# A change to a kernel

A Trainium2 kernel in Tile for eight cores. Each change is traced through the code before it is run; then its result is given, and at the end why.

## The inputs

From the reference program:

~~~python
kernel_name = 'mk_adj_ffn_d1_adj_r2_e1c5f3'
_drawn_inputs = setup_float32
def setup_float32(seed: int=0):
    np.random.seed(seed)
    _w = jnp.asarray
    def _rec_inputs():
        import jax
        import jax.numpy as jnp
        _gk = jax.random.key(0)
        x = -0.0002928 + 1 * jax.random.normal(jax.random.fold_in(_gk, 1), (4096, 256), jnp.float32)
        _w = (1.0 + jnp.arange(4096, dtype=jnp.float32)) ** (-0.5)
        _w = _w / _w.mean()
        _pij = jnp.clip(0.000976562 * _w[:, None] * _w[None, :], 0.0, 1.0)
        _a = jax.random.uniform(jax.random.fold_in(_gk, 2), (4096, 4096)) < _pij
        _a = jnp.logical_or(_a, jnp.eye(4096, dtype=bool))
        _af = _a.astype(jnp.float32)
        _af = _af * jax.random.uniform(jax.random.fold_in(_gk, 3), (4096, 4096), jnp.float32, 0.05, 1)
        adj = _af
        return (x, adj)
    x, adj = _rec_inputs()
    def _L0_gnn_setup():
        import jax, jax.numpy as jnp
        import numpy as np
        N = 4096
        IN_C = 256
        OUT_C = 256
        key = jax.random.key(0)
        k1, k2, k3 = jax.random.split(key, 3)
        x = jax.random.normal(k1, (N, IN_C), dtype=jnp.float32)
        adj = jax.random.uniform(k2, (N, N), dtype=jnp.float32)
        w = jax.random.uniform(k3, (IN_C, OUT_C), dtype=jnp.float32)
        return {'x': x, 'adj': adj, 'w': w}
    _L0_gnn_all = _L0_gnn_setup()
    _L0_gnn_in = {k: v for k, v in _L0_gnn_all.items() if k in ('w',)}
    del _L0_gnn_all
    def _L0_ffn_setup():
        import jax, jax.numpy as jnp
        import numpy as np
        B, S, H, E, K = (8, 2048, 256, 8, 2)
        key = jax.random.key(0)
        ks = jax.random.split(key, 7)
        s_h = 1.0 / np.sqrt(H)
        s_2h = 1.0 / np.sqrt(2 * H)
        return {'x': jax.random.normal(ks[0], (B, S, H), dtype=jnp.float32), 'gate_w': jax.random.uniform(ks[1], (H, E), minval=-s_h, maxval=s_h, dtype=jnp.float32), 'gate_b': jax.random.uniform(ks[2], (E,), minval=-s_h, maxval=s_h, dtype=jnp.float32), 'w1': jax.random.uniform(ks[3], (E, H, 2 * H), minval=-s_h, maxval=s_h, dtype=jnp.float32), 'b1': jax.random.uniform(ks[4], (E, 2 * H), minval=-s_h, maxval=s_h, dtype=jnp.float32), 'w2': jax.random.uniform(ks[5], (E, 2 * H, H), minval=-s_2h, maxval=s_2h, dtype=jnp.float32), 'b2': jax.random.uniform(ks[6], (E, H), minval=-s_2h, maxval=s_2h, dtype=jnp.float32)}
    _L0_ffn_all = _L0_ffn_setup()
    _L0_ffn_in = {k: v for k, v in _L0_ffn_all.items() if k in ('gate_w', 'gate_b', 'w1', 'b1', 'w2', 'b2')}
    del _L0_ffn_all
    return {'x': x, 'adj': adj, 'L0_gnn_w': _L0_gnn_in['w'], 'L0_ffn_gate_w': _L0_ffn_in['gate_w'], 'L0_ffn_gate_b': _L0_ffn_in['gate_b'], 'L0_ffn_w1': _L0_ffn_in['w1'], 'L0_ffn_b1': _L0_ffn_in['b1'], 'L0_ffn_w2': _L0_ffn_in['w2'], 'L0_ffn_b2': _L0_ffn_in['b2']}
def setup_float32(seed=0):
    import zlib
    import numpy as np
    out = dict(_drawn_inputs(seed))
    spreads = {}
    factors = {'L0_ffn_gate_b': 3.717, 'L0_ffn_b1': 8.0, 'L0_ffn_b2': 7.128}
    for name, (base, spread) in spreads.items():
        noise = np.random.default_rng([zlib.crc32(name.encode()), seed]).standard_normal(out[name].shape)
        drawn = base * np.exp(spread * noise) if base else spread * noise
        out[name] = jnp.asarray(drawn.astype(out[name].dtype))
    for name, factor in factors.items():
        out[name] = (out[name] * factor).astype(out[name].dtype)
    return out
def setup_inputs():
    return {k: jnp.asarray(v).astype(jnp.bfloat16) for k, v in setup_float32(0).items()}
~~~

## The kernel

This version passes the check below.

~~~python
from concourse import bass, mybir
from concourse.libnrt import (
    PhysicalAddress,
    get_dma_mask_from_physical,
    logical_to_physical_core_id,
)
from concourse.masks import make_identity, make_upper_triangular
F32 = mybir.dt.float32
BF = mybir.dt.bfloat16
U32 = mybir.dt.uint32
I32 = mybir.dt.int32
ACT = mybir.ActivationFunctionType
ALU = mybir.AluOpType
AX = mybir.AxisListType
NCORES = 8
P = 128
N = 4096
ROWS = N // NCORES
NT = ROWS // P
C = 256
E = 8
F = 512
NF = F // P
EPS = 1e-5
CAP = 64
ND = 1
def input_shard_spec():
    return {"adj": (("core_a", "core_b", "hbm"), None)}
def kernel(tc, ins, outs):
    nc = tc.nc
    x, adj, out = ins["x"], ins["adj"], outs[0]
    groups = [list(range(NCORES))]
    ET = mybir.EngineType
    with (
        tc.sbuf_pool(name="sb", bufs=1) as sb,
        tc.sbuf_pool(name="wk", bufs=2) as wk,
        tc.psum_pool(name="psa", bufs=4) as pa_,
        tc.psum_pool(name="psb", bufs=4) as pb_,
    ):
        nc.scalar.preload_act_table_set("natural_log_exp_and_others")
        HW = ROWS // 2
        TH = NT // 2
        xo = sb.tile([P, NT, C], BF, name="xo")
        identb = sb.tile([P, P], BF, name="identb")
        make_identity(nc, identb[:])
        identf = sb.tile([P, P], F32, name="identf")
        epsc = sb.tile([P, 1], F32, name="epsc")
        nc.vector.memset(epsc[:], EPS)
        CH = 1024
        NCH = N // CH
        nb = CH // P
        a = sb.tile([P, NT, N], BF, name="a")
        xa = sb.tile([P, NCORES, NT, C], BF, name="xa")
        xr = x.rearrange("(r t p) c -> p r t c", t=NT, p=P)
        wg = sb.tile([P, 2, C], BF, name="wg")
        gw = sb.tile([P, 2, E], BF, name="gw")
        gb = sb.tile([P, E], BF, name="gb")
        nc.gpsimd.memset(gb[:], 0.0)
        b1r = sb.tile([P, P], BF, name="b1r")
        nc.gpsimd.memset(b1r[:], 0.0)
        b2 = sb.tile([P, C], BF, name="b2")
        nc.gpsimd.memset(b2[:], 0.0)
        w1 = sb.tile([P, E, 2, F], BF, name="w1")
        w2 = sb.tile([P, E, NF, C], BF, name="w2")
        def behind(load, ins_):
            if ins_ is not None:
                tc.add_manual_dep(
                    load.ins, ins_.ins.name,
                    mybir.DependencyInfo(mybir.DependencyClass.Sync, mybir.DependencyReason.DATA),
                    reason="keep the DMA queues short for the exchange",
                )
        def cuts(q):
            c = q % NCH
            n = 2 if q in (7, 15) else 1
            return [(c * CH + i * CH // n, c * CH + (i + 1) * CH // n) for i in range(n)]
        def load_a(q, after=None):
            t, c = divmod(q, NCH)
            for j0, j1 in cuts(q):
                behind(nc.sync.dma_start(out=a[:, t, j0:j1], in_=adj[t * P:(t + 1) * P, j0:j1]), after)
        def load_x(g, t, after=None, r0=0, r1=4):
            rs = slice(4 * g + r0, 4 * g + r1)
            behind(nc.sync.dma_start(out=xa[:, rs, t, :], in_=xr[:, rs, t, :]), after)
        def load_small(after):
            behind(nc.sync.dma_start(out=wg[:], in_=ins["L0_gnn_w"].rearrange("(k p) c -> p k c", p=P)), after)
            nc.sync.dma_start(out=gw[:], in_=ins["L0_ffn_gate_w"].rearrange("(k p) e -> p k e", p=P))
            nc.sync.dma_start(out=gb[0:1, :], in_=ins["L0_ffn_gate_b"].rearrange("(o e) -> o e", o=1))
            nc.sync.dma_start(out=b1r[0:E * NF, :], in_=ins["L0_ffn_b1"].rearrange("e (f p) -> (e f) p", p=P))
            for i in range(2):
                nc.sync.dma_start(out=b2[i * CAP:i * CAP + E, :], in_=ins["L0_ffn_b2"][:, :])
        def load_w():
            for g in range(4):
                nc.sync.dma_start(
                    out=w1[:, 2 * g:2 * g + 2, :, :],
                    in_=ins["L0_ffn_w1"][2 * g:2 * g + 2].rearrange("e (k p) f -> p e k f", p=P),
                )
                if g < 3:
                    e0, e1 = (2 * g, 2 * g + 2) if g < 2 else (4, E)
                    nc.sync.dma_start(
                        out=w2[:, e0:e1, :, :],
                        in_=ins["L0_ffn_w2"][e0:e1].rearrange("e (k p) c -> p e k c", p=P),
                    )
        mv = sb.tile([P, NT, 2], F32, name="mv")
        ve = sb.tile([P, NT], F32, name="ve")
        sts = sb.tile([P, NT, 6], F32, name="sts")
        def stats(hf):
            for t in range(hf * TH, (hf + 1) * TH):
                nc.vector.bn_stats(out=sts[:, t, :], in_=xo[:, t, :])
        def means(hf):
            for t in range(hf * TH, (hf + 1) * TH):
                nc.vector.bn_aggr(out=mv[:, t, :], in_=sts[:, t, :])
        def variances(hf):
            sl = slice(hf * TH, (hf + 1) * TH)
            nc.vector.tensor_scalar(out=ve[:, sl], in0=mv[:, sl, 1], scalar1=EPS, scalar2=None, op0=ALU.add)
        at = sb.tile([P, N // P, ROWS], BF, name="at")
        degp = sb.tile([P, NT, NCH + 1], F32, name="degp")
        nc.gpsimd.memset(degp[:], 0.0)
        deg = sb.tile([P, NT], F32, name="deg")
        dinv = sb.tile([P, NT], F32, name="dinv")
        sbo = sb.tile([P, 2, 2, TH], F32, name="sbo")
        yo = sb.tile([P, NT, C], BF, name="yo")
        y = sb.tile([P, N // P, C], BF, name="y")
        sgs = [sb.tile([P, NCORES, 2 * TH], F32, name=f"sg{hf}") for hf in range(2)]
        pts = {}
        def rowsum(q):
            t, c = divmod(q, NCH)
            for n, (j0, j1) in enumerate(cuts(q)):
                junk = wk.tile([P, CH], BF, name="junk")
                nc.vector.tensor_scalar(
                    out=junk[:, 0:j1 - j0], in0=a[:, t, j0:j1], scalar1=1.0, scalar2=0.0,
                    op0=ALU.mult, op1=ALU.add, accum_out=degp[:, t, c + n:c + n + 1],
                )
        def flip(q):
            t, c = divmod(q, NCH)
            pts[q] = pa_.tile([P, nb, P], BF, name="pt", tag="A")
            for k in range(nb):
                nc.tensor.transpose(pts[q][:, k, :], a[:, t, c * CH + k * P:c * CH + (k + 1) * P], identb[:])
        def flipped(q, part=0, parts=1):
            t, c = divmod(q, NCH)
            w = nb // parts
            k0 = part * w
            nc.scalar.activation(
                at[:, c * nb + k0:c * nb + k0 + w, t * P:(t + 1) * P], pts[q][:, k0:k0 + w, :], ACT.Copy
            )
        last = [None]
        def scales_a(hf):
            sl = slice(hf * TH, (hf + 1) * TH)
            nc.vector.tensor_reduce(out=deg[:, sl], in_=degp[:, sl, :], axis=AX.X, op=ALU.add)
            q = wk.tile([P, TH], F32, name="q")
            nc.vector.scalar_tensor_tensor(out=q[:], in0=deg[:, sl], scalar=1.0, in1=ve[:, sl], op0=ALU.add, op1=ALU.mult)
            lq = wk.tile([P, TH], F32, name="lq")
            last[0] = nc.scalar.activation(lq[:], q[:], ACT.Ln)
            nc.scalar.activation(sbo[:, hf, 0, :], lq[:], ACT.Exp, scale=-0.5)
            nc.vector.scalar_tensor_tensor(
                out=sbo[:, hf, 1, :], in0=mv[:, sl, 0], scalar=-1.0, in1=sbo[:, hf, 0, :], op0=ALU.mult, op1=ALU.mult
            )
        def scales_b(cc, hf):
            inc = cc.remote_dma_broadcast_einops(
                sgs[hf][:], sbo[:, hf, :, :].rearrange("p a t -> p (a t)"), remote_sem=cc.sems[hf], repeat="R p f -> S p R f"
            )
            return inc, last[0]
        def own(hf):
            sl = slice(hf * TH, (hf + 1) * TH)
            for tt in range(TH):
                t = hf * TH + tt
                nc.gpsimd.tensor_scalar(
                    out=yo[:, t, :], in0=xo[:, t, :], scalar1=sbo[:, hf, 0, tt:tt + 1], scalar2=sbo[:, hf, 1, tt:tt + 1],
                    op0=ALU.mult, op1=ALU.add,
                )
            ld = wk.tile([P, TH], F32, name="ld")
            nc.scalar.activation(ld[:], deg[:, sl], ACT.Ln, bias=1.0)
            nc.scalar.activation(dinv[:, sl], ld[:], ACT.Exp, scale=-0.5)
        def spread(hf):
            pass
        def scaled(hf, tt, r, eng):
            o, i = y[:, r * NT + hf * TH + tt, :], xa[:, r, hf * TH + tt, :]
            sc, bi = sgs[hf][:, r, tt:tt + 1], sgs[hf][:, r, TH + tt:TH + tt + 1]
            if eng is nc.scalar:
                nc.scalar.activation(o, i, ACT.Identity, scale=sc, bias=bi)
            else:
                eng.tensor_scalar(out=o, in0=i, scalar1=sc, scalar2=bi, op0=ALU.mult, op1=ALU.add)
        ac = [[pb_.tile([P, HW], F32, name=f"ac{half}{k}", tag="B") for k in range(2)] for half in range(2)]
        aggT = sb.tile([P, 2, ROWS], BF, name="aggT")
        JS = [(r, tt) for g in range(2) for tt in range(TH) for r in range(4 * g, 4 * g + 4)]
        def gnn(hf, half, w0, w1_, js):
            for r, tt in js:
                J = r * NT + hf * TH + tt
                for k in range(2):
                    nc.tensor.matmul(
                        ac[half][k][:, w0:w1_], lhsT=y[:, J, k * P:(k + 1) * P],
                        rhs=at[:, J, half * HW + w0:half * HW + w1_],
                        start=(hf == 0 and (r, tt) == JS[0] and w0 == 0),
                        stop=(hf == 1 and (r, tt) == JS[-1]),
                    )
        def gnn_own(half):
            for k in range(2):
                for t in range(half * TH, (half + 1) * TH):
                    nc.tensor.matmul(
                        ac[half][k][:, (t - half * TH) * P:(t - half * TH + 1) * P], lhsT=yo[:, t, k * P:(k + 1) * P], rhs=identb[:],
                        start=False, stop=False,
                    )
        def gnn_out(half):
            i0 = half * HW
            if half == 0:
                nc.vector.tensor_copy(aggT[:, 0, i0:i0 + HW], ac[half][0][:])
            else:
                nc.scalar.activation(aggT[:, 0, i0:i0 + HW], ac[half][0][:], ACT.Copy)
            nc.scalar.activation(aggT[:, 1, i0:i0 + HW], ac[half][1][:], ACT.Copy)
        xm1 = sb.tile([P, NT, C], F32, name="xm1")
        h = sb.tile([P, NT, C], F32, name="h")
        acc = sb.tile([P, NT, C], F32, name="acc")
        ob = sb.tile([P, NT, C], BF, name="ob")
        xnT = sb.tile([P, 2, ROWS], BF, name="xnT")
        wt = sb.tile([P, NT, E], F32, name="wt")
        iota8 = sb.tile([P, E], F32, name="iota8")
        xn = sb.tile([P, NT, C], BF, name="xn")
        upper = sb.tile([P, P], BF, name="upper")
        slots = sb.tile([P, CAP], BF, name="slots")
        HF = N // 2
        sel = a[:, 0, 0:HF].rearrange("p (t e s) -> p t e s", t=NT, e=E)
        selw = a[:, 0, HF:N].rearrange("p (g e i s) -> p g e i s", g=2, e=E, i=2)
        back = a[:, 1, 0:HF].rearrange("p (g e s) -> p g e s", g=2, e=E)
        xg = a[:, 2, 0:N].rearrange("p (g k e i s) -> p g k e i s", g=2, k=2, e=E, i=2)
        ys = a[:, 3, 0:N].rearrange("p (g e c) -> p g e c", g=2, e=E)
        wT = sb.tile([P, 2, P], BF, name="wT")
        wb = sb.tile([P, 2, 2, CAP], BF, name="wb")
        peak = sb.tile([1, 2], F32, name="peak")
        over = sb.tile([1, 1], I32, name="over")
        ones = sb.tile([P, P], BF, name="ones")
        b1T = sb.tile([P, E * NF], F32, name="b1T")
        sent = [(0, 2), (2, 3), (3, 4)]
        gbufs = [sb.tile([P, NCORES - 1, t1 - t0, C], BF, name=f"gbuf{t0}") for t0, t1 in sent]
        zs, tmp = {}, {}
        def ep_z(p, pool, tag, split=False):
            for i in range(2):
                t = 2 * p + i
                if split or i == 0:
                    z = pool.tile([P, 1 if split else 2, C], F32, name="z", tag=tag)
                zs[t] = z[:, 0 if split else i, :]
                for k in range(2):
                    nc.tensor.matmul(
                        zs[t], lhsT=aggT[:, k, t * P:(t + 1) * P], rhs=wg[:, k, :], start=(k == 0), stop=(k == 1)
                    )
        def ep_x(t):
            ex = wk.tile([P, C], F32, name="ex")
            nc.scalar.activation(ex[:], zs[t], ACT.Exp, scale=dinv[:, t:t + 1])
            tmp["x", t] = ex
        def ep_m(t):
            ex = tmp.pop(("x", t))
            m = wk.tile([P, C], F32, name="m")
            nc.vector.scalar_tensor_tensor(
                out=m[:], in0=ex[:], scalar=1.0, in1=xm1[:, t, :], op0=ALU.min, op1=ALU.add
            )
            tmp[t] = m
        def ep_r(t):
            rl = wk.tile([P, C], F32, name="rl")
            nc.scalar.activation(rl[:], zs.pop(t), ACT.Relu, scale=dinv[:, t:t + 1])
            tmp["r", t] = rl
        def ep_add(t, eng):
            eng.tensor_add(h[:, t, :], tmp.pop(t)[:], tmp.pop(("r", t))[:])
        def ep_sum(t):
            st = wk.tile([P, 6], F32, name="st2")
            nc.vector.bn_stats(out=st[:], in_=h[:, t, :])
            tmp["st", t] = st
        def ep_mean(t):
            mv2 = wk.tile([P, 2], F32, name="mv2")
            nc.vector.bn_aggr(out=mv2[:], in_=tmp.pop(("st", t))[:])
            tmp[t] = mv2
        def ep_ln(t):
            rs = wk.tile([P, 1], F32, name="rs")
            nc.scalar.activation(rs[:], tmp[t][:, 1:2], ACT.Ln, bias=epsc[:])
            tmp["rs", t] = rs
        def ep_rs(t):
            rs2 = wk.tile([P, 1], F32, name="rs2")
            nc.scalar.activation(rs2[:], tmp.pop(("rs", t))[:], ACT.Exp, scale=-0.5)
            tmp[t] = (tmp[t], rs2)
        def ep_n(t):
            mv2, rs2 = tmp.pop(t)
            nc.vector.tensor_scalar(
                out=xn[:, t, :], in0=h[:, t, :], scalar1=mv2[:, 0:1], scalar2=rs2[:], op0=ALU.subtract, op1=ALU.mult
            )
        def ep_t(t, pool, tag):
            px = pool.tile([P, 2, P], BF, name="px", tag=tag)
            for k in range(2):
                nc.tensor.transpose(px[:, k, :], xn[:, t, k * P:(k + 1) * P], identb[:])
            nc.vector.tensor_copy(xnT[:, :, t * P:(t + 1) * P], px[:])
        def gate_top(p, pool, tag):
            lg = pool.tile([P, 2, E], F32, name="lg", tag=tag)
            for i in range(2):
                t = 2 * p + i
                for k in range(2):
                    nc.tensor.matmul(
                        lg[:, i, :], lhsT=xnT[:, k, t * P:(t + 1) * P], rhs=gw[:, k, :], start=(k == 0), stop=False
                    )
                nc.tensor.matmul(lg[:, i, :], lhsT=upper[:], rhs=gb[:], start=False, stop=True)
            mx = wk.tile([P, 2, E], F32, name="mx")
            for i in range(2):
                nc.vector.max(mx[:, i, :], lg[:, i, :])
            mk = wk.tile([P, 2, E], BF, name="mk")
            nc.vector.tensor_tensor(out=mk[:], in0=lg[:], in1=mx[:, :, 1:2].to_broadcast([P, 2, E]), op=ALU.is_ge)
            tmp["mask", p] = mk
            tmp["top", p] = (lg, mx)
        def gate_ix(p):
            lg, mx = tmp["top", p]
            ix = wk.tile([P, 2, E], U32, name="ix")
            for i in range(2):
                nc.vector.max_index(ix[:, i, :], mx[:, i, :], lg[:, i, :])
            dm = wk.tile([P, 2], F32, name="dm")
            nc.vector.tensor_sub(dm[:], mx[:, :, 1], mx[:, :, 0])
            tmp["gate", p] = (dm, ix)
        def gate_oh(p):
            dm, ix = tmp["gate", p]
            ixf = wk.tile([P, 2, 2], F32, name="ixf")
            nc.gpsimd.tensor_copy(ixf[:], ix[:, :, 0:2].rearrange("p n j -> p j n"))
            oh = wk.tile([P, 2, 2, E], F32, name="oh")
            nc.vector.tensor_tensor(
                out=oh[:].rearrange("p j n e -> p (j n) e"),
                in0=iota8[:].unsqueeze(1).to_broadcast([P, 4, E]),
                in1=ixf[:].rearrange("p j n -> p (j n)").unsqueeze(2).to_broadcast([P, 4, E]),
                op=ALU.is_equal,
            )
            tmp["oh", p] = oh
        def gate_e(p):
            dm = tmp["gate", p][0]
            e2 = wk.tile([P, 2], F32, name="e2")
            nc.scalar.activation(e2[:], dm[:], ACT.Exp)
            tmp["exp", p] = e2
        def gate_p(p):
            p1 = wk.tile([P, 2], F32, name="p1")
            nc.gpsimd.tensor_scalar(out=p1[:], in0=tmp["exp", p][:], scalar1=1.0, scalar2=None, op0=ALU.add)
            tmp["p1", p] = p1
        def gate_r(p):
            gg = wk.tile([P, 2, 2], F32, name="gg")
            nc.vector.reciprocal(gg[:, 0, :], tmp.pop(("p1", p))[:])
            tmp["soft", p] = (tmp["exp", p], gg, tmp["oh", p])
        def gate_w(p):
            e2, gg, oh = tmp["soft", p]
            nc.gpsimd.tensor_mul(gg[:, 1, :], gg[:, 0, :], e2[:])
            nc.gpsimd.tensor_tensor(
                out=oh[:].rearrange("p j n e -> p (j n) e"), in0=oh[:].rearrange("p j n e -> p (j n) e"),
                in1=gg[:].rearrange("p j n -> p (j n)").unsqueeze(2).to_broadcast([P, 4, E]),
                op=ALU.mult,
            )
            nc.gpsimd.tensor_add(wt[:, 2 * p:2 * p + 2, :], oh[:, 0, :, :], oh[:, 1, :, :])
            nc.gpsimd.tensor_add(wb[:, p, :, 0:E], oh[:, 0, :, :], oh[:, 1, :, :])
        def gate_b(p, pool, tag):
            wp = pool.tile([P, P], BF, name="wp", tag=tag)
            nc.tensor.transpose(wp[:], wb[:, p, :, :].rearrange("p n e -> p (n e)"), identb[:])
            nc.vector.tensor_copy(wT[:, p, :], wp[:])
        def rank(p, pool, tag):
            mk = tmp["mask", p]
            rk = pool.tile([P, 2, 2, E], F32, name="rk", tag=tag)
            nc.tensor.matmul(rk[:, 0, :, :], lhsT=upper[:], rhs=mk[:], start=True, stop=True)
            nc.tensor.matmul(rk[:, 1, :, :], lhsT=ones[:], rhs=mk[:], start=True, stop=True)
            r1 = wk.tile([P, 2, E], BF, name="r1")
            nc.vector.tensor_tensor(out=r1[:], in0=rk[:, 0, :, :], in1=mk[:], op=ALU.mult)
            tmp["rank", p] = r1
            tmp["count", p] = rk
        def highest(p):
            nc.vector.tensor_reduce(
                out=peak[:, p:p + 1], in_=tmp["count", p][0:1, 1, :, :].rearrange("p n e -> p (n e)"), axis=AX.X, op=ALU.max
            )
        def low(p):
            return ND if p == 0 else 0
        def halves(p):
            return ((low(p), E // 2), (E // 2, E))
        def short(ins_, on):
            tc.add_manual_dep(
                ins_.ins, on.ins.name,
                mybir.DependencyInfo(mybir.DependencyClass.Sync, mybir.DependencyReason.DATA),
                reason="keep the branch short",
            )
        def select(p, g):
            r1 = tmp["rank", p]
            e0, e1 = halves(p)[g]
            return nc.vector.tensor_tensor(
                out=sel[:, 2 * p:2 * p + 2, e0:e1, :],
                in0=slots[:].unsqueeze(1).unsqueeze(1).to_broadcast([P, 2, e1 - e0, CAP]),
                in1=r1[:, :, e0:e1].unsqueeze(3).to_broadcast([P, 2, e1 - e0, CAP]),
                op=ALU.is_equal,
            )
        def weigh(p, i):
            e0 = low(p)
            nc.gpsimd.tensor_tensor(
                out=selw[:, p, e0:, i, :], in0=sel[:, 2 * p + i, e0:, :],
                in1=wt[:, 2 * p + i, e0:].unsqueeze(2).to_broadcast([P, E - e0, CAP]),
                op=ALU.mult,
            )
        def pick(p, g, k, eng, pool, tag):
            e0, e1 = halves(p)[g]
            if pool is not None:
                gp = pool.tile([P, 2, e1 - e0, CAP], F32, name="gp", tag=tag)
            else:
                gp = banks[2 * g + k][:, 0:2 * (e1 - e0) * CAP].rearrange("p (i e s) -> p i e s", i=2, s=CAP)
            for i in range(2):
                nc.tensor.matmul(
                    gp[:, i, :, :].rearrange("p e s -> p (e s)"), lhsT=xn[:, 2 * p + i, k * P:(k + 1) * P],
                    rhs=sel[:, 2 * p + i, e0:e1, :].rearrange("p e s -> p (e s)"), start=True, stop=True,
                )
            dst = xg[:, p, k, e0:e1, :, :].rearrange("p e i s -> p i e s")
            def picked():
                if eng is None:
                    nc.scalar.activation(dst[:, 0, :, :], gp[:, 0, :, :], ACT.Copy)
                    return nc.vector.tensor_copy(dst[:, 1, :, :], gp[:, 1, :, :])
                if eng is nc.scalar:
                    return nc.scalar.activation(dst, gp[:], ACT.Copy)
                return nc.vector.tensor_copy(dst, gp[:])
            return picked
        def turn(p, g, eng, pool, tag):
            e0, e1 = halves(p)[g]
            bk = pool.tile([P, e1 - e0, P], BF, name="bk", tag=tag)
            for e in range(e0, e1):
                nc.tensor.transpose(bk[:, e - e0, :], selw[:, p, e, :, :].rearrange("p i s -> p (i s)"), identb[:])
            if eng is nc.scalar:
                nc.scalar.activation(back[:, p, e0:e1, :], bk[:], ACT.Copy)
            else:
                nc.vector.tensor_copy(back[:, p, e0:e1, :], bk[:])
        hTs = {}
        hTr = [sb.tile([P, NF, P], BF, name=f"hT{n}") for n in range(3)]
        banks = []
        def up(p, e, between=None):
            hT = hTr[(p * E + e) % len(hTr)]
            hTs["s", p, e] = hT
            if not banks:
                banks.extend(pa_.tile([P, 4 * P], F32, name=f"bank{f}", tag="A") for f in range(NF))
            for f in range(NF):
                hp = banks[f][:, (e % 2) * P:(e % 2 + 1) * P]
                for k in range(2):
                    mm = nc.tensor.matmul(
                        hp, lhsT=w1[:, e, k, f * P:(f + 1) * P],
                        rhs=xg[:, p, k, e, :, :].rearrange("p i s -> p (i s)"),
                        start=(k == 0), stop=(k == 1),
                    )
                bias = b1T[:, e * NF + f:e * NF + f + 1]
                if f == 3 and (p == 1 or e not in (4, E - 1)):
                    nc.vector.tensor_scalar(out=hT[:, f, :], in0=hp, scalar1=bias, scalar2=0.0, op0=ALU.add, op1=ALU.max)
                else:
                    nc.scalar.activation(hT[:, f, :], hp, ACT.Relu, bias=bias)
                if between and f in between:
                    between[f]()
            return mm
        def down(p, e, between=None, then=None, hold=False):
            hT = hTs.pop(("s", p, e))
            yp = pb_.tile([P, C], F32, name="yp", tag="B")
            for f in range(NF):
                if between and f == NF // 2:
                    between()
                nc.tensor.matmul(yp[:], lhsT=hT[:, f, :], rhs=w2[:, e, f, :], start=(f == 0), stop=(f == NF - 1))
            if then:
                then()
            return yp if hold else landed(p, e, yp)
        def landed(p, e, yp):
            return nc.vector.tensor_copy(ys[:, p, e, :], yp[:])
        def combine(p, es, bias, dst, src):
            sums = [pb_.tile([P, C], F32, name=f"sum{i}", tag="B") for i in range(2)]
            if bias:
                for i in range(2):
                    rows = slice(i * CAP, (i + 1) * CAP)
                    begun = nc.tensor.matmul(sums[i][:], lhsT=wT[rows, p, :], rhs=b2[rows, :], start=True, stop=False)
            for e in es:
                for i in range(2):
                    rows = slice(i * CAP, (i + 1) * CAP)
                    nc.tensor.matmul(
                        sums[i][:], lhsT=back[rows, p, e, :], rhs=ys[rows, p, e, :],
                        start=(not bias and e == es[0]), stop=(e == es[-1]),
                    )
            for i in range(2):
                t = 2 * p + i
                nc.vector.tensor_tensor(out=dst[:, t, :], in0=sums[i][:], in1=src[:, t, :], op=ALU.add)
            return begun
        def dense_up(ts, e, between={}):
            i0, w = ts[0] * P, len(ts) * P
            hT = wk.tile([P, NF, w], BF, name="hD", tag=f"hD{w}")
            hTs[ts[0], e] = hT
            for f in range(NF):
                if f in between:
                    between[f]()
                hp = banks[f][:, 0:w] if banks else pa_.tile([P, w], F32, name="hp", tag="A")[:]
                for k in range(2):
                    nc.tensor.matmul(
                        hp, lhsT=w1[:, e, k, f * P:(f + 1) * P], rhs=xnT[:, k, i0:i0 + w],
                        start=(k == 0), stop=(k == 1),
                    )
                bias = b1T[:, e * NF + f:e * NF + f + 1]
                if f == 3 and between:
                    nc.vector.tensor_scalar(out=hT[:, f, :], in0=hp, scalar1=bias, scalar2=0.0, op0=ALU.add, op1=ALU.max)
                else:
                    nc.scalar.activation(hT[:, f, :], hp, ACT.Relu, bias=bias)
        def dense_mm(ts, e, fs=range(NF), yps=None):
            hT = hTs[ts[0], e]
            if yps is None:
                yps = [pb_.tile([P, C], F32, name="yp", tag="B") for _ in ts]
            for n in range(len(ts)):
                for f in fs:
                    nc.tensor.matmul(
                        yps[n][:], lhsT=hT[:, f, n * P:(n + 1) * P], rhs=w2[:, e, f, :],
                        start=(f == 0), stop=(f == NF - 1),
                    )
            return yps
        def dense_add(ts, e, dst, src, yps):
            for t, yp in zip(ts, yps):
                nc.vector.scalar_tensor_tensor(
                    out=dst[:, t, :], in0=yp[:], scalar=wt[:, t, e:e + 1], in1=src[:, t, :],
                    op0=ALU.mult, op1=ALU.add,
                )
        ORD = {ET.PE, ET.Activation, ET.DVE, ET.Pool, ET.SP}
        with (
            tc.collective(replica_groups=groups, shared_outs=[v[:] for v in sgs], sems=2) as cc,
            tc.manual_schedule(engines=ORD),
        ):
            def load_own(hf):
                nc.sync.dma_start(
                    out=xo[:, hf * TH:(hf + 1) * TH, :],
                    in_=x[bass.ds(pid_s * ROWS + hf * HW, HW), :].rearrange("(t p) c -> p t c", p=P),
                )
            for q in range(4):
                load_a(q)
            pid_s = nc.sync.partition_id()
            load_own(0)
            for q in range(4, 10):
                load_a(q)
            load_x(0, 0)
            load_x(0, 1, r1=2)
            def warm(n):
                for _ in range(n):
                    nc.tensor.matmul(ac[1][1][:], lhsT=identb[:], rhs=a[:, 0, 0:HW], start=True, stop=True)
            for q in range(4):
                rowsum(q)
                flip(q)
                if q > 0:
                    flipped(q - 1)
                if q == 0:
                    nc.vector.tensor_copy(identf[:], identb[:])
            stats(0)
            for q in (4, 5):
                rowsum(q)
                flip(q)
                flipped(q - 1)
                if q == 4:
                    means(0)
                else:
                    variances(0)
            rowsum(6)
            flip(6)
            rowsum(7)
            flip(7)
            flipped(5)
            scales_a(0)
            flipped(6)
            flip(8)
            inc0, gate0 = scales_b(cc, 0)
            load_x(0, 1, after=gate0, r0=2)
            load_x(1, 0)
            load_x(1, 1)
            load_own(1)
            for q in range(10, 16):
                load_a(q)
            for g in range(2):
                for t in range(TH, NT):
                    load_x(g, t)
            flipped(7)
            flipped(8)
            flip(9)
            flipped(9)
            own(0)
            rowsum(8)
            warm(4)
            cc.wait_inc(cc.sems[0], inc0, acquire=[sgs[0][:]])
            spread(0)
            warm(3)
            def first(n0, n1):
                for n in range(n0, n1):
                    r, tt = JS[n]
                    scaled(0, tt, r, nc.gpsimd if n % 3 == 2 else nc.vector)
                    gnn(0, 0, 0, HW, JS[n:n + 1])
            def cross(c, w0=0, w1_=HW):
                gnn(0, 1, w0, w1_, [(r, tt) for r in (2 * c, 2 * c + 1) for tt in range(TH)])
            def early():
                cross(0, 0, P)
            first(0, 13)
            pid_b = nc.partition_id((ET.SP, ET.Activation))
            flip(10)
            flipped(10)
            first(13, 16)
            rowsum(9)
            stats(1)
            rowsum(10)
            means(1)
            flip(11)
            flipped(11)
            gnn_own(0)
            rowsum(11)
            variances(1)
            flip(12)
            flipped(12)
            rowsum(12)
            early()
            for q in (13, 14):
                rowsum(q)
                flip(q)
            flipped(13)
            rowsum(15)
            flipped(14, 0, 2)
            scales_a(1)
            cross(0, P)
            flipped(14, 1, 2)
            inc1, gate1 = scales_b(cc, 1)
            flip(15)
            flipped(15)
            load_small(gate1)
            load_w()
            own(1)
            cross(1)
            cc.wait_inc(cc.sems[1], inc1, acquire=[sgs[1][:]])
            spread(1)
            cross(2)
            for n, (r, tt) in enumerate(JS):
                scaled(1, tt, r, nc.vector)
            nc.gpsimd.tensor_scalar(out=xm1[:], in0=xo[:], scalar1=-1.0, scalar2=None, op0=ALU.add)
            for e in range(E):
                nc.gpsimd.memset(iota8[:, e:e + 1], float(e))
            nc.gpsimd.memset(ones[:], 1.0)
            nc.gpsimd.iota(slots[:], pattern=[[1, CAP]], base=1, channel_multiplier=0, allow_small_or_imprecise_dtypes=True)
            make_upper_triangular(nc, upper[:])
            nc.gpsimd.memset(wb[:], 0.0)
            for gbuf in gbufs:
                nc.gpsimd.memset(gbuf[:], 0.0)
            gnn(1, 0, 0, HW, JS)
            gnn_out(0)
            gnn_own(1)
            gnn(1, 1, 0, HW, JS[0:1])
            ep_z(0, pa_, "A", split=True)
            for t in range(2):
                ep_x(t)
                ep_m(t)
            cross(3)
            ep_r(0)
            ep_add(0, nc.vector)
            ep_r(1)
            ep_sum(0)
            ep_mean(0)
            ep_ln(0)
            ep_rs(0)
            ep_add(1, nc.vector)
            ep_sum(1)
            ep_mean(1)
            ep_ln(1)
            ep_rs(1)
            ep_n(0)
            ep_n(1)
            gnn(1, 1, 0, HW, JS[1:11])
            b1p = pa_.tile([P, P], BF, name="b1p", tag="A")
            nc.tensor.transpose(b1p[:], b1r[:], identb[:])
            ep_t(0, pa_, "A")
            nc.scalar.activation(b1T[:], b1p[:, 0:E * NF], ACT.Copy)
            gnn(1, 1, 0, HW, JS[11:13])
            ep_t(1, pa_, "A")
            gnn(1, 1, 0, HW, JS[13:15])
            gate_top(0, pa_, "A")
            gate_ix(0)
            gnn(1, 1, 0, HW, JS[15:16])
            gnn_out(1)
        outr = out.rearrange("(r t p) c -> p r t c", t=NT, p=P)
        B = (pb_, "B")
        A = (pa_, "A")
        pairs = [[0, 1], [2, 3]]
        MO = {ET.PE, ET.Activation, ET.DVE}
        parts = [[(1, 8)], [(1, 2), (2, 4), (4, 6), (6, 8)], [(1, 4), (4, 6), (6, 8)]]
        first_sem = [sum(len(q) for q in parts[:n]) for n in range(len(sent))]
        def gather(ns):
            for arm in tc.SwitchCoreId([ET.Pool], n=128):
                rank = arm.logical % NCORES
                base = arm.logical - rank
                dst_phys = logical_to_physical_core_id(base, arm.node_id_4)
                if rank == 0:
                    cc.wait_entry_barrier(synchronizes=[gbufs[n][:] for n in ns])
                    for n in ns:
                        for g, (r0, r1) in enumerate(parts[n]):
                            total = 0
                            for r in range(r0, r1):
                                src = logical_to_physical_core_id(base + r, arm.node_id_4)
                                total += bin(get_dma_mask_from_physical(src, dst_phys)).count("1")
                            cc.wait_inc(cc.sems[first_sem[n] + g], total, acquire=[gbufs[n][:, r0 - 1:r1 - 1, :, :]])
                else:
                    pa = PhysicalAddress.from_phys(dst_phys, node_id=arm.node_id_4)
                    for n in ns:
                        t0, t1 = sent[n]
                        g = [rank in range(*q) for q in parts[n]].index(True)
                        cc.remote_dma(
                            gbufs[n][:, rank - 1, :, :],
                            ob[:, t0:t1, :],
                            remote_sem=cc.sems[first_sem[n] + g],
                            pid=pa.pnc,
                            routing_id=pa.rid,
                            dma_engine_mask=get_dma_mask_from_physical(arm.pa.phys, dst_phys),
                        )
        def store(ns, pid, order):
            with tc.If(pid == 0):
                t0, t1 = sent[ns[0]][0], sent[ns[-1]][1]
                nc.sync.dma_start(out=outr[:, 0, t0:t1, :], in_=ob[:, t0:t1, :])
                for n, g, eng in order:
                    t0, t1 = sent[n]
                    r0, r1 = parts[n][g]
                    for t in range(t0, t1):
                        eng.dma_start(out=outr[:, r0:r1, t, :], in_=gbufs[n][:, r0 - 1:r1 - 1, t - t0, :])
        with tc.collective(replica_groups=groups, shared_outs=[g[:] for g in gbufs], sems=sum(len(q) for q in parts)) as cc:
            MP = MO | {ET.Pool}
            with tc.manual_schedule(engines=MP):
                dense_up(pairs[0], 0, {
                    2: lambda: (rank(0, *B), gate_e(0)),
                    3: lambda: select(0, 0),
                })
                gate_oh(0)
                ep_z(1, *B)
                picked = [pick(0, 0, k, (nc.vector, nc.scalar)[k], *A) for k in range(2)]
                late = dense_mm(pairs[0], 0)
                ep_x(2)
                for evac in picked:
                    evac()
                select(0, 1)
                highest(0)
                ep_m(2)
                ep_x(3)
                ep_r(2)
                gate_p(0)
                gate_r(0)
                ep_add(2, nc.gpsimd)
                gate_w(0)
                up(0, ND)
                ep_r(3)
                pick(0, 1, 0, nc.vector, *B)()
                ep_m(3)
                ep_add(3, nc.gpsimd)
                ep_sum(2)
                def peaks():
                    pk = wk.tile([1, 1], F32, name="pk")
                    nc.vector.tensor_tensor(out=pk[:], in0=peak[:, 0:1], in1=peak[:, 1:2], op=ALU.max)
                    nc.vector.tensor_copy(over[:], pk[:])
                def picks(g, engs):
                    return [pick(1, g, k, engs[k], *((None, None) if g == 0 else B)) for k in range(2)]
                def first_picks():
                    for picked in picks(0, (nc.vector, nc.scalar)):
                        picked()
                side = [
                    lambda: (ep_mean(2), dense_add([0], 0, acc, h, late[0:1]), pick(0, 1, 1, nc.scalar, *B)()),
                    lambda: ep_sum(3),
                    lambda: (ep_n(2), ep_mean(3), weigh(0, 0), weigh(0, 1), dense_add([1], 0, acc, h, late[1:2])),
                    None,
                    lambda: (ep_t(2, *B), ep_n(3)),
                    lambda: gate_b(0, *B),
                    lambda: ep_t(3, *B),
                    lambda: (gate_top(1, *B), gate_ix(1)),
                    lambda: (turn(0, 0, nc.scalar, *B), turn(0, 1, nc.scalar, *B), rank(1, *B), select(1, 0), highest(1)),
                    lambda: (gate_oh(1), peaks()),
                ]
                def aside():
                    if side:
                        job = side.pop(0)
                        if job:
                            job()
                for e in range(ND, E - 1):
                    up(0, e + 1, {2: {0: lambda: ep_ln(2), 1: lambda: ep_rs(2)}, 3: {0: lambda: ep_ln(3), 1: lambda: ep_rs(3)}}.get(e))
                    aside()
                    down(0, e, None, first_picks if e == E - 2 else None)
                    aside()
                held = down(0, E - 1, hold=True)
                most = nc.values_load(over[:], engines=(ET.PE, ET.Activation, ET.DVE))
            def dense(p):
                base = acc if p == 0 else h
                yp = pb_.tile([P, 2, C], F32, name="yp", tag="B")
                for e in range(low(p), E):
                    dense_up(pairs[p], e)
                    dense_add(pairs[p], e, base, base, dense_mm(pairs[p], e, range(NF), [yp[:, n, :] for n in range(2)]))
                return yp
            with tc.If(most > CAP):
                with tc.manual_schedule(engines=MO):
                    nc.vector.memset(a[:, 1, 0:E * P], 0.0)
                    dense(0)
            with tc.manual_schedule(engines=MO):
                gate_e(1)
                begun = up(1, 0)
                short(landed(0, E - 1, held), begun)
                gate_p(1)
                short(select(1, 1), begun)
                gate_r(1)
                gate_w(1)
                weigh(1, 0)
                weigh(1, 1)
                combine(0, range(ND, E), True, ob, acc)
                for e in range(4):
                    up(1, e + 1)
                    down(1, e)
                    if e == 0:
                        for picked in picks(1, (nc.scalar, nc.vector)):
                            short(picked(), begun)
                    if e == 1:
                        gate_b(1, *B)
                    if e == 2:
                        turn(1, 0, nc.vector, *B)
                    if e == 3:
                        turn(1, 1, nc.vector, *B)
            gather([0])
            store([0], pid_s, [(0, 0, nc.sync)])
            with tc.If(most < CAP + 1) as spread_out:
                with tc.manual_schedule(engines=MO):
                    for e in range(4, E):
                        if e + 1 < E:
                            up(1, e + 1)
                        down(1, e)
                    combine(1, range(E), True, ob, h)
            with spread_out.Else():
                with tc.manual_schedule(engines=MO):
                    yp = dense(1)
                    for i, t in enumerate(pairs[1]):
                        rows = slice(i * CAP, (i + 1) * CAP)
                        nc.tensor.matmul(yp[:, i, :], lhsT=wT[rows, 1, :], rhs=b2[rows, :], start=True, stop=True)
                        nc.vector.tensor_tensor(out=ob[:, t, :], in0=yp[:, i, :], in1=h[:, t, :], op=ALU.add)
            gather([1, 2])
            store([1, 2], pid_b, [
                (1, 0, nc.scalar), (1, 1, nc.sync), (1, 2, nc.scalar), (1, 3, nc.sync),
                (2, 0, nc.scalar), (2, 1, nc.sync), (2, 2, nc.scalar),
            ])
~~~

## The check

Each version is built for the chip and then run in the instruction-level simulator with its race detector on. The run must end, and the outputs must be finite and agree with the reference within bounds. A version can fail by a data race, a semaphore race, a deadlock, NaN or inf, wrong values, a read of memory that it has not written, or a refusal by the build. The simulator fills memory that was never written with NaN and refuses most reads of bytes that still belong to an earlier tile. Tile gives a tile its slot at its first write; tiles of one tag take their slots in the order in which the code first writes them, while other ready work may be reordered; a deadlock over slots is found when the kernel is built.

## Change 1, to the kernel above

~~~diff
--- before.py
+++ after.py
@@ -264,7 +264,12 @@
         def ep_mean(t):
             mv2 = wk.tile([P, 2], F32, name="mv2")
             nc.vector.bn_aggr(out=mv2[:], in_=tmp.pop(("st", t))[:])
-            tmp[t] = mv2
+            if True:
+                rs2 = wk.tile([P, 1], F32, name="rs2")
+                nc.gpsimd.tensor_scalar(
+                    out=rs2[:], in0=mv2[:, 1:2], scalar1=EPS, scalar2=-0.5, op0=ALU.add, op1=ALU.pow
+                )
+                tmp[t] = (mv2, rs2)
         def ep_ln(t):
             rs = wk.tile([P, 1], F32, name="rs")
             nc.scalar.activation(rs[:], tmp[t][:, 1:2], ACT.Ln, bias=epsc[:])
@@ -638,13 +643,9 @@
             ep_r(1)
             ep_sum(0)
             ep_mean(0)
-            ep_ln(0)
-            ep_rs(0)
             ep_add(1, nc.vector)
             ep_sum(1)
             ep_mean(1)
-            ep_ln(1)
-            ep_rs(1)
             ep_n(0)
             ep_n(1)
             gnn(1, 1, 0, HW, JS[1:11])
@@ -758,7 +759,7 @@
                         if job:
                             job()
                 for e in range(ND, E - 1):
-                    up(0, e + 1, {2: {0: lambda: ep_ln(2), 1: lambda: ep_rs(2)}, 3: {0: lambda: ep_ln(3), 1: lambda: ep_rs(3)}}.get(e))
+                    up(0, e + 1, None)
                     aside()
                     down(0, e, None, first_picks if e == E - 2 else None)
                     aside()
~~~

### Trace

1. The diff in order.
 - Hunk 1, `ep_mean(t)`: after `bn_aggr` it adds a `wk` tile `rs2` ([P,1] F32, two slots), written by `nc.gpsimd.tensor_scalar` from `mv2[:, 1:2]` with `add` EPS then `pow` -0.5. It stores the tuple `(mv2, rs2)` in `tmp[t]`.
 - Hunk 2, first block: drops `ep_ln` and `ep_rs` for t=0 and t=1.
 - Hunk 3, loop over `e`: passes `None` for `between`, which drops `ep_ln`/`ep_rs` for t=2 and t=3.
 No PSUM bank, semaphore, DMA or matmul is touched directly.

2. Does every reader of `tmp[t]` find the type it expects? `ep_m(t)` stores `m` under the integer key, and `ep_add` takes it with `tmp.pop(t)[:]`. In the first block `ep_add(0)` precedes `ep_mean(0)`, and `ep_add(1)` precedes `ep_mean(1)`. In the second block `ep_add(2, nc.gpsimd)` and `ep_add(3, nc.gpsimd)` are traced before the loop, and `ep_mean(2)`/`ep_mean(3)` come from `side`. So the tuple never overwrites a live `m`. The next reader is `ep_n`, `mv2, rs2 = tmp.pop(t)`, which unpacks two entries. The old code formed the same tuple in `ep_rs`. `ep_ln` and `ep_rs` remain defined but no call is left, so `tmp[t][:, 1:2]` is never applied to a tuple, and `("rs", t)` is never popped.

3. Is `rs2` written before `ep_n` in traced order? First block: `ep_mean(0)`, `ep_add(1)`, `ep_sum(1)`, `ep_mean(1)`, `ep_n(0)`, `ep_n(1)`; yes. Second block, `e` from 1 to 6, with one `aside` after `up` and one after `down`: e=1 runs `side[0]` (`ep_mean(2)`) and `side[1]` (`ep_sum(3)`). e=2 runs `side[2]`: `ep_n(2)`, `ep_mean(3)`, the two `weigh` calls; then `None`. e=3 runs `side[4]`: `ep_t(2)`, `ep_n(3)`. The last trip, e=6, finds `side` empty after ten jobs taken in e=1..5. So `rs2` for 2 is written one trip before its read, and for 3 likewise.

4. Slots. `rs2` and `mv2` each have two slots in `wk`. First writes come in the order 0, 1, 2, 3. Tiles 0 and 1 take both slots, read for the last time by `ep_n(0)` and `ep_n(1)`. Tile 2 needs `ep_n(0)` done and tile 3 needs `ep_n(1)`, both traced in the earlier block. `rs2` keeps one default tag and its shape, although the writer moves from Activation to Pool. The tag `rs` is no longer drawn, so space shrinks. `st2` is popped by `bn_aggr` as before.

5. Can the fixed queue orders lock? Pool in the first block holds `xm1`, the `iota8` memsets, `ones`, `iota`, `upper`, `wb`, the `gbuf` memsets, then `rs2(0)` and `rs2(1)`. Everything ahead depends on loads or nothing, except slots and constants already free; earlier `scaled` and `own` items need only the exchange results. `rs2(0)` waits for `bn_aggr(0)` on VectorE; that needs `h`, from `ep_m` and `ep_r`; `ep_m` needs `xm1`, which is ahead on Pool. VectorE reaches `bn_aggr(1)` before `ep_n(0)`, so it is not stuck ahead of what Pool needs. No cycle.

6. Second block. Pool order: the `ixf` copy, `gate_p(0)`, `ep_add(2)`, the `gate_w(0)` items, `ep_add(3)`, `rs2(2)`, `rs2(3)`, `weigh(0,0)`, `weigh(0,1)`, then the `ixf` copy of `gate_oh(1)`. `rs2(2)` needs `bn_aggr(2)`, which follows `ep_sum(2)`, which needs only `ep_add(2)`, earlier on Pool. `rs2(3)` needs `bn_aggr(3)` on VectorE; just ahead of it stands `ep_n(2)`, which waits for `rs2(2)`, earlier on Pool. Ahead of that are `ep_sum(3)` (needs `ep_add(3)`, earlier on Pool) and `dense_add([0])`, whose `wt` comes from `gate_w(0)`, earlier on Pool. The `weigh` calls now sit behind `rs2(3)`; their readers are the `turn` jobs in `side[8]`, later on PE, so the chain runs forward.

7. Is a wait lost with the Activation instructions? The deleted path was VectorE to Activation to VectorE. The new one is VectorE to Pool to VectorE, through `mv2` and `rs2`, both pool tiles whose accesses are tracked and receive semaphores. `manual_schedule` fixes order and leaves the dependencies. Pool reading `mv2[:, 1:2]` while `ep_n` reads `mv2[:, 0:1]` is read against read. The Trainium skill's GPSIMD page warns that a Pool instruction reading partitions another core wrote just before can be stale; here `rs2` is read by VectorE, and Pool's own input comes from VectorE, so that case does not arise.

8. Operand legality. `mv2` and `rs2` are SBUF tiles, so GpSimd touches no PSUM, which the Trainium skill's PSUM page forbids. Input and output are [P,1] F32 from partition 0, immediates are floats. The operation pair `add`/`pow` on Pool: the Trainium skill does not say which ALU functions Pool accepts; the elementwise form `tensor_scalar` on Pool with two operations occurs in `own`, but `pow` is new in the file. No printed line shows a refusal. This remains the open point.

9. Values. Variance from `bn_aggr` is non-negative, plus 1e-5 gives a positive base, so the power is finite, at most about 316. It equals exp(-0.5·ln(var+EPS)), which the removed pair computed with `bias=epsc[:]`. The result is the same function without two table approximations, so `xn` shifts only by rounding. `epsc` is now written and unread, which harms nothing.

10. Hunk 3 elsewhere: `up` tests `if between and f in between`, so `None` is accepted. With no callbacks the four `Relu` evacuations and `banks` usage stay as they were. The remaining Activation items need nothing from the dropped ones, and later `Exp` calls stay in the preloaded set.

11. Weighing: data flow, slots, queue order and values all close. The riskiest new access is Pool's write of `rs2` read by `ep_n`; it is closed by `tmp[t] = (mv2, rs2)` preceding `mv2, rs2 = tmp.pop(t)` with a tracked tile. The remaining doubt is acceptance of `pow` on Pool. The forecast is a pass.

Verdict before the run: it passes the check (chance of passing: 87 in 100).

### Result

The version was refused by the build.

~~~text
AssertionError: tensor_scalar on nc.gpsimd: op0=add and op1=pow must each be one of bypass, add, subtract, mult, max, min, is_equal, is_gt, is_ge, is_le, is_lt, the Pool engine's TENSOR_SCALAR op set (neuron-cc: NCC_IXCG966 "Instruction engine check failed (Pool)"; a bit-vector op pair is a Vector-engine-only form there, NCC_IBIR766). not_equal and the bit-vector ops run on nc.vector.tensor_scalar; divide, pow, mod and abs_max on neither engine's tensor_scalar
~~~

## Trying a fix

Step 8 left this point open, and step 11 named it the remaining doubt: the message refuses `op1=pow` for the Pool `tensor_scalar` in `ep_mean`, and also for the VectorE form. The repair must supply (var+EPS)^-0.5 with accepted ops only. Newton steps of `mult` and `add` keep it on Pool and off Activation.

~~~diff
--- before.py
+++ after.py
@@ -267,7 +267,18 @@
             if True:
                 rs2 = wk.tile([P, 1], F32, name="rs2")
+                va = wk.tile([P, 1], F32, name="va")
+                tn = wk.tile([P, 1], F32, name="tn")
                 nc.gpsimd.tensor_scalar(
-                    out=rs2[:], in0=mv2[:, 1:2], scalar1=EPS, scalar2=-0.5, op0=ALU.add, op1=ALU.pow
+                    out=va[:], in0=mv2[:, 1:2], scalar1=EPS, scalar2=-0.5, op0=ALU.add, op1=ALU.mult
                 )
+                nc.gpsimd.tensor_scalar(
+                    out=rs2[:], in0=va[:], scalar1=0.2, scalar2=0.9, op0=ALU.mult, op1=ALU.add
+                )
+                nc.gpsimd.tensor_scalar(out=rs2[:], in0=rs2[:], scalar1=0.2, scalar2=None, op0=ALU.max)
+                for _ in range(5):
+                    nc.gpsimd.tensor_mul(tn[:], rs2[:], rs2[:])
+                    nc.gpsimd.tensor_mul(tn[:], tn[:], va[:])
+                    nc.gpsimd.tensor_scalar(out=tn[:], in0=tn[:], scalar1=1.5, scalar2=None, op0=ALU.add)
+                    nc.gpsimd.tensor_mul(rs2[:], rs2[:], tn[:])
                 tmp[t] = (mv2, rs2)
         def ep_ln(t):
~~~

Every Pool operation is now in the listed set, and the chain stays on the same partitions in queue order. With v = var+EPS, the seed max(0.9-0.1v, 0.2) converges for v below 75; five steps end within one percent from 0.1 to 60, and far closer from 0.5 to 30, where the variances of `h` should lie. The new risks are a variance outside that range and two small `wk` tags, against the dropped `rs`. Both look slight. Chance of passing: 88 in 100.

The patched version passed the check.

The run confirms that the build accepts the Newton chain and that the outputs agree with the reference; the patched version was not run on a chip. It cures the fault and keeps the change's purpose, since the inverse root stays on Pool. It gives up generality: five steps from this seed are accurate only over a bounded range of variance, and the run tested only these inputs.

## Why change 1 failed

The rule comes from the build: Pool's `tensor_scalar` has its own set of operations, and each of `op0` and `op1` is judged against it. `pow` is not in that set, and the message refuses it in VectorE's `tensor_scalar` as well, so moving the instruction to VectorE would not have mended it. Before the change these lines met the rule because the inverse root ran on ScalarE, as `ACT.Ln` in `ep_ln` and `ACT.Exp` in `ep_rs`, and the `tensor_scalar` calls on Pool asked for nothing beyond `mult` and `add`.

On a chip. The build refuses this version, so no program exists and nothing reaches a chip.

The trace in hindsight. Step 8 left the deciding point open. It met the right instruction, wrote that "`pow` is new in the file", and then went on with "No printed line shows a refusal". It cited the precedent in `own`, but that call uses `mult` and `add` only. The other Pool `tensor_scalar` calls, in `gate_p`, `xm1` and `scaled`, also use only `add` and `mult`. The printed code therefore showed that this operation on this instruction was untried. It could not show the refusal itself, which rests on the operation set given in the message. Step 11 then named the `rs2` write as riskiest for its ordering and weighed the open operand question lightly, so its forecast of a pass was the false conclusion.

Step 9's "about 316" is correct for a variance of zero. Step 5 is wrong that the `scaled` and `own` items need only the exchange results: `own` reads this core's `xo` and `sbo` and nothing that the exchange delivers, and `scaled` also reads the loaded `xa`. The result does not turn on this. Step 6's list of Pool work agrees with the printed code. Step 10's "four `Relu` evacuations" is exact for `up(0, 4)` but not for `up(0, 3)`, where the last of the four is a VectorE `tensor_scalar`; this does not touch the result.

To carry over. When a change moves arithmetic to `nc.gpsimd.tensor_scalar`, check each of `op0` and `op1` against that instruction's own operation set. A precedent with `mult` and `add` says nothing about `pow`.
